# A change to a kernel

A Trainium2 kernel in raw Bass. Each change is traced through the code before it is run; then its result is given, and at the end why.

## The inputs

From the reference program:

~~~python
kernel_name = 'mk_seq_postln_d2_jaxref_r8_f00cc0'
~~~

The reference program's inputs, by name, type and shape:

~~~text
L0_attn_hidden_states: float32 [4, 512, 256]
L0_attn_qkv_w: float32 [6144, 256]
L0_attn_out_w: float32 [256, 2048]
L0_attn_gate_w: float32 [2048, 256]
L0_attn_norm_w: float32 [2048]
L0_ffn_shared_w1: float32 [2, 256, 176]
L0_ffn_shared_b1: float32 [2, 176]
L0_ffn_shared_w2: float32 [2, 176, 256]
L0_ffn_shared_b2: float32 [2, 256]
L0_ffn_routed_w1: float32 [16, 256, 176]
L0_ffn_routed_b1: float32 [16, 176]
L0_ffn_routed_w2: float32 [16, 176, 256]
L0_ffn_routed_b2: float32 [16, 256]
L0_ffn_centroids: float32 [16, 256]
L0_ffn_bias: float32 [16]
L1_attn_W_xproj: float32 [160, 256]
L1_attn_b_xproj: float32 [160]
L1_attn_W_dt: float32 [256, 128]
L1_attn_b_dt: float32 [256]
L1_attn_A_log: float32 [256, 16]
L1_ffn_W_up: float32 [1024, 256]
L1_ffn_b_up: float32 [1024]
L1_ffn_W_down: float32 [128, 1024]
L1_ffn_b_down: float32 [128]
L1_ffn_W_q: float32 [1024, 128]
L1_ffn_keys: float32 [8, 45, 2, 64]
L1_ffn_down_embed: float32 [2048, 128]
L1_ffn_up_embed: float32 [2048, 256]
~~~

## The kernel

This version passes the check below. Parts that the changes do not touch are left out, as marked.

~~~python
import concourse.bass as bass
from concourse import mybir
from contextlib import ExitStack, contextmanager
FP32 = mybir.dt.float32
FP32R = mybir.dt.float32r
BF16 = mybir.dt.bfloat16
U32 = mybir.dt.uint32
I32 = mybir.dt.int32
ALU = mybir.AluOpType
ACT = mybir.ActivationFunctionType
AX = mybir.AxisListType
ds = bass.ds
P = 128
BATCH, SEQ, DM = 4, 512, 256
TOKENS = BATCH * SEQ
TILES = TOKENS // P
BLK = 512
NBLK = TOKENS // BLK
KD = DM // P
LN_EPS = 1e-5
ONE_BITS = 0x3F80
def wait_apart(eng, sem, value, passed):
    eng.wait_ge(sem, value)
    eng.sem_inc(passed, 1)
def need(eng, sem, value):
    if not (isinstance(value, int) and value <= 0):
        eng.wait_ge(sem, value)
def need_apart(eng, sem, value, passed):
    if isinstance(value, int):
        need(eng, sem, value)
    else:
        wait_apart(eng, sem, value, passed)
class Scope:
# ... lines 34 to 48 left out
    def ps(self, name, shape=(P, 512), dt=FP32):
        return self.ctx.enter_context(self.nc.psum_tensor(f"{self.prefix}_ps_{name}", list(shape), dt))
# ... lines 51 to 85 left out
HEADS, HD = 32, 64
FEAT = HEADS * HD
PAIRS = HEADS // 2
# ... lines 89 to 92 left out
def gate_phase(nc, M, D, G, load_first, cut_first):
    with scope(nc, "gt") as s:
# ... lines 95 to 97 left out
        bank = [s.ps(f"bank{n}") for n in range(4)]
# ... lines 99 to 105 left out
        with nc.Block() as block:
            @block.sync
            def _(sp):
                sp.sem_inc(w_low, HALVES)
# ... lines 110 to 117 left out
            def _(pool):
                with pool.Fori(0, TURNS) as i:
                    for j in range(HALVES):
                        pool.wait_ge(w_loaded[j], i * 16 + 16)
                        wait_apart(pool, product, done(i, BATCH * (j + 1) - 1 - UNITS), M.passed)
                        nc.gpsimd.tensor_copy(wH[j][:, :, :], w[j][:, :, :]).then_inc(w_high, 1)
                        wait_apart(pool, w_high, i * HALVES + j + 1, M.passed)
                        nc.gpsimd.tensor_tensor(wL[j][:, :, :], w[j][:, :, :], wH[j][:, :, :].bitcast(FP32),
                                                ALU.subtract).then_inc(w_low, 1)
                cut_first(pool)
            @block.vector
            def _(dve):
                for b in range(BATCH):
                    t = slice(b * BLK, (b + 1) * BLK)
                    dve.wait_ge(x_high, b + 1)
                    nc.vector.tensor_tensor(M.xL[:, :, t], M.xT[:, :, t], M.xH[:, :, t].bitcast(FP32),
                                            ALU.subtract).then_inc(x_low, 1)
            @block.tensor
            def _(pe):
                pe.sem_inc(product, UNITS)
# ... lines 138 to 154 left out
            def _(act):
                for b in range(BATCH):
                    t = slice(b * BLK, (b + 1) * BLK)
                    nc.scalar.activation(M.xH[:, :, t], M.xT[:, :, t], ACT.Copy).then_inc(x_high, 1)
                act.sem_inc(gate, UNITS)
                with act.Fori(0, TURNS) as i:
                    for j in range(HALVES):
                        for b in range(BATCH):
                            k = j * BATCH + b
                            act.wait_ge(product, done(i, k))
                            nc.scalar.activation(G[:, ds(i * HALVES + j, 1), b * BLK:(b + 1) * BLK],
                                                 bank[k % 4][:, :].unsqueeze(1), ACT.Sigmoid).then_inc(gate, 1)
# ... lines 167 to 182 left out
def attention_phase(nc, M, D, G, squares_sum):
    with scope(nc, "at") as s:
# ... lines 185 to 198 left out
        def load_tables(sp, j, a):
            for to, name in ((tbl[j][:, :], "decay"), (nw[j][:, :], "norm_w")):
                sp.dma_start(to, D[name][ds(a, 1), :, :].rearrange("o p f -> (o p) f")).then_inc(t_loaded[j], 16)
        def load_v(sp, a):
            for j in range(HALVES):
                of = D["qkv_w"][ds(a + j, 1), :, :].rearrange("o p (k f) -> p (o k) f", k=KD)[:, :, 2 * P:3 * P]
                sp.dma_start(wv[:, :, j * P:(j + 1) * P], of).then_inc(wv_loaded, 16)
# ... lines 206 to 257 left out
        with nc.Block() as block:
            @block.sync
            def _(sp):
                with sp.Fori(0, TURNS) as i:
                    wait_apart(sp, q_product, done(i, UNITS - 2) - UNITS, M.passed)
                    load(sp, 0, i * HALVES + HALVES)
                    wait_apart(sp, v_product, v_done(i, BATCH - 1, 1) - UNITS, M.passed)
                    load_v(sp, i * HALVES + HALVES)
                    wait_apart(sp, q_product, done(i, UNITS - 1) - UNITS, M.passed)
                    load(sp, 1, i * HALVES + HALVES + 1)
                    wait_apart(sp, gated, done(i, UNITS - 2), M.passed)
                    load_tables(sp, 0, i * HALVES + HALVES)
                    wait_apart(sp, gated, done(i, UNITS - 1), M.passed)
# ... lines 271 to 273 left out
            def project_v(pe, i, b, half):
                pe.wait_ge(v_ready, v_done(i, b, half) - 1)
                for t in range(2):
                    start = b * BLK + (2 * half + t) * P
                    to = ps_v[:, 2 * t * P:2 * (t + 1) * P]
# ... lines 279 to 284 left out
            def project(pe, i, k):
# ... lines 286 to 292 left out
                for ready, bank, done_sem, col in ((k_ready, ps_k, k_product, P), (q_ready, ps_q, q_product, 0)):
# ... lines 294 to 352 left out
            def _(act):
                for sem in (q_ready, k_ready, v_ready, squared):
                    act.sem_inc(sem, UNITS)
# ... lines 356 to 375 left out
                with act.Fori(0, TURNS) as i:
# ... lines 377 to 383 left out
            def _(dve):
                nc.vector.memset(ps_state[:, :], 0.0).then_inc(zeroed, 1)
                dve.sem_inc(k_decay_ready, UNITS)
                dve.sem_inc(weights_ready, 2 * UNITS)
                dve.sem_inc(state_step, (CHUNKS - 1) * UNITS)
                dve.sem_inc(gated, UNITS)
                with dve.Fori(0, TURNS) as i:
                    for k in range(UNITS):
# ... lines 392 to 396 left out
                        nc.vector.tensor_tensor(
                            k_decayed[:, :, :].rearrange("p t (h e) -> p t h e", h=2),
                            ps_kt[:, 0:(CHUNKS - 1) * P].rearrange("p (t h e) -> p t h e", t=CHUNKS - 1, h=2),
                            t_[:, 3 * P:3 * P + 2].unsqueeze(1).unsqueeze(3).broadcast_to([P, CHUNKS - 1, 2, HD]),
                            ALU.mult).then_inc(k_decay_ready, 1)
                        dve.wait_ge(scores, done(i, k) - UNITS)
                        dve.wait_ge(attended, done(i, k - 1))
                        for h in range(2):
                            nc.vector.tensor_tensor(
                                weights[:, h, :].rearrange("p (t q) -> p t q", t=CHUNKS),
                                ps_score[h][:, :].rearrange("p (t q) -> p t q", t=CHUNKS),
                                t_[:, h * P:(h + 1) * P].unsqueeze(1).broadcast_to([P, CHUNKS, P]),
                                ALU.mult).then_inc(weights_ready, 1)
                        dve.wait_ge(state_product, done(i, k) - UNITS)
                        nc.vector.tensor_copy(state[:, 0, :], ps_state[:, 0:P]).then_inc(state_step, 1)
                        for t in range(1, CHUNKS - 1):
                            dve.wait_ge(state_step, done(i, k - 1, CHUNKS - 1) + t)
                            nc.vector.scalar_tensor_tensor(state[:, t, :], state[:, t - 1, :],
                                                           t_[:, 3 * P + 2:3 * P + 3],
                                                           ps_state[:, t * P:(t + 1) * P],
                                                           ALU.mult, ALU.add).then_inc(state_step, 1)
                        dve.wait_ge(squared, done(i, k))
                        g = G[:, ds(i * HALVES + j, 1), b * BLK:(b + 1) * BLK]
                        nc.vector.scalar_tensor_tensor(g, ps_out[:, :].unsqueeze(1), nw[j][:, 0:1], g,
                                                       ALU.mult, ALU.mult).then_inc(gated, 1)
            @block.gpsimd
            def _(pool):
                nc.gpsimd.memset(squares_sum[:, :], 0.0).then_inc(summed, 1)
                pool.wait_ge(summed, 1)
                pool.sem_inc(summed, UNITS - 1)
                pool.sem_inc(q_decay_ready, UNITS)
                pool.sem_inc(attended, UNITS)
                with pool.Fori(0, TURNS) as i:
                    for k in range(UNITS):
# ... lines 431 to 435 left out
                        nc.gpsimd.tensor_tensor(q_decayed[:, :, :],
                                                qT[n][:, P:BLK].rearrange("p (t q) -> p t q", t=CHUNKS - 1),
                                                tbl[j][:, 2 * P:3 * P].unsqueeze(1).broadcast_to([P, CHUNKS - 1, P]),
                                                ALU.mult).then_inc(q_decay_ready, 1)
# ... lines 440 to 447 left out
class Residual:
    TPB = BLK // P
    def __init__(self, nc, M, s, residual):
        self.nc, self.M, self.residual = nc, M, residual
        self.y = s.sb("branch", [P, KD, BLK])
        self.bank = [s.ps(f"turned{n}") for n in range(KD)]
        self.turned = s.sem("turned")
        self.added = s.sem("added")
    def tensor(self, pe, i, y_sem, y_value, y=None):
        y = self.y if y is None else y
        nc = self.nc
        pe.wait_ge(y_sem, y_value)
        pe.wait_ge(self.added, i * KD + KD)
        for t in range(self.TPB):
            for c in range(KD):
                last = nc.tensor.transpose(self.bank[t // 2][:, (t % 2) * DM + c * P:(t % 2) * DM + (c + 1) * P],
                                           y[:, c, t * P:(t + 1) * P], self.M.ident[:, :])
            if t % 2:
                last.then_inc(self.turned, 1)
    def vector(self, dve, i, stats=True):
        for h in range(KD):
            x = self.M.x[:, ds(i * self.TPB + 2 * h, 2), :]
            dve.wait_ge(self.turned, i * KD + h + 1)
            self.nc.vector.scalar_tensor_tensor(x, x, float(self.residual),
                                                self.bank[h][:, :].rearrange("p (t d) -> p t d", t=2),
# ... lines 473 to 479 stand in the diff
                                    self.M.x[:, n, :].rearrange("p o d -> p (o d)")
                                    ).then_inc(self.M.norm_sems["stat"], 1)
NORM_SEMS = ("stat", "aggregate", "spread", "root", "scale", "normed", "turned")
def layernorm_phase(nc, M, out=None, stats_ready=True):
    GROUP = 4
    GROUPS = TILES // GROUP
    with scope(nc, f"ln{M.norms}") as s:
        before_t, before_g = M.norms * TILES, M.norms * GROUPS
        M.norms += 1
        mv = s.sb("mv", [P, TILES, 2])
        var = s.sb("var", [P, TILES])
        rstd = s.sb("rstd", [P, TILES])
        banks = [s.ps(f"bank{n}") for n in range(8)]
        stat, aggregate, spread, root, scale, normed, turned = (M.norm_sems[n] for n in NORM_SEMS)
        def tiles(g):
            return range(g * GROUP, (g + 1) * GROUP)
        def part(g):
            return slice(g * GROUP, (g + 1) * GROUP)
        with nc.Block() as block:
            @block.vector
            def _(dve):
                def spreads(g):
                    if not stats_ready:
                        for t in tiles(g):
                            nc.vector.bn_stats(M.stats[:, t, :], M.x[:, t, :]).then_inc(stat, 1)
                    for t in tiles(g):
                        dve.wait_ge(stat, before_t + t + 1)
                        nc.vector.bn_aggr(mv[:, t, :], M.stats[:, t, :]).then_inc(aggregate, 1)
# ... lines 508 to 510 left out
                def normalize(g):
                    dve.wait_ge(root, before_g + g + 1)
                    nc.vector.reciprocal(rstd[:, part(g)], rstd[:, part(g)]).then_inc(scale, 1)
                    dve.wait_ge(scale, before_g + g + 1)
                    for t in tiles(g):
                        nc.vector.tensor_scalar(M.x[:, t, :], M.x[:, t, :], mv[:, t, 0:1], rstd[:, t:t + 1],
                                                ALU.subtract, ALU.mult).then_inc(normed, 1)
# ... lines 518 to 523 left out
            def _(act):
                def copies(g):
                    for t in range(g * GROUP, (g + 1) * GROUP, 2):
                        act.wait_ge(turned, before_t + t + 2)
                        nc.scalar.activation(M.xT[:, :, t * P:(t + 2) * P],
                                             banks[t // 2][:, :].rearrange("p (k t) -> p k t", k=KD), ACT.Copy)
# ... lines 530 to 543 left out
                                banks[t // 2][:, c * DM + (t % 2) * P:c * DM + (t % 2 + 1) * P],
                                M.x[:, t, c * P:(c + 1) * P], M.ident[:, :])
                        last.then_inc(turned, 1)
            @block.sync
            def _(sp):
                if out is not None:
                    rows = out.rearrange("b s d -> (b s) d").rearrange("(n p) d -> p n d", p=P)
                    for g in range(GROUPS):
                        sp.wait_ge(normed, before_t + (g + 1) * GROUP)
                        sp.dma_start(rows[:, part(g), :], M.x[:, part(g), :]).then_inc(M.stored, 16)
                    sp.wait_ge(M.stored, GROUPS * 16)
def projection_phase(nc, M, D, G, squares_sum):
    with scope(nc, "pr") as s:
        wo, woL = s.sb_both("wo", [P, PAIRS, DM])
        woH = M.xL[:, :, :].rearrange("p k t -> p (k t)").rearrange("p (a d) -> p a d", a=PAIRS)
        inv = squares_sum
        NG = 3
# ... lines 561 to 568 stand in the diff
        G_high, G_low, used = s.sem_cleared("G_high"), s.sem_cleared("G_low"), s.sem_cleared("used")
# ... lines 570 to 577 stand in the diff
                for n in range(LOADS):
                    part = slice(n * PAIRS // LOADS, (n + 1) * PAIRS // LOADS)
                    sp.dma_start(wo[:, part, :], D["out_w"].rearrange("(a p) d -> p a d", p=P)[:, part, :]
                                 ).then_inc(wo_loaded[n], 16)
                sp.dma_start(M.x[:, :, :], D["x"].rearrange("(n p) d -> p n d", p=P)).then_inc(x_loaded, 16)
            @block.gpsimd
            def _(pool):
                for a in range(PAIRS):
                    pool.wait_ge(wo_loaded[a * LOADS // PAIRS], 16)
                    nc.gpsimd.tensor_copy(woH[:, a, :], wo[:, a, :]).then_inc(wo_high, 1)
                    pool.wait_ge(wo_high, a + 1)
                    nc.gpsimd.tensor_tensor(woL[:, a, :], wo[:, a, :], woH[:, a, :].bitcast(FP32), ALU.subtract
# ... lines 590 to 612 stand in the diff
                for n in range(NBLK):
# ... lines 614 to 648 stand in the diff
EXPERTS = ROUTED + SHARED
PARTS = 3
FTILES = -(-EXPERTS * FF // P)
LOADS = 5
FPL = FTILES // LOADS
CUT_EARLY = 4
def gate_segments(f):
    rows, r = [], f * P
    while r < (f + 1) * P:
        if r < EXPERTS * FF:
            e, end = r // FF, min((r // FF + 1) * FF, (f + 1) * P)
            rows.append((r - f * P, end - f * P, e, 1))
        elif r < EXPERTS * (FF + 1):
            end = EXPERTS * (FF + 1)
            rows.append((r - f * P, end - f * P, 0, EXPERTS))
        else:
            end = (f + 1) * P
# ... lines 666 to 668 left out
def router_phase(nc, M, gates, D, load_weights, cut_weights):
    with scope(nc, "ro") as s:
# ... lines 671 to 679 left out
        ps_scoreT, ps_score = s.ps("scoreT"), s.ps("score")
        ps_turned = [s.ps(f"turned{n}") for n in range(NBLK)]
# ... lines 682 to 684 left out
        with nc.Block() as block:
# ... lines 686 to 694 left out
            def _(pe):
                pe.wait_ge(loaded, 32)
                for c in range(KD):
                    for n in range(NBLK):
# ... lines 699 to 712 left out
            def _(act):
                act.wait_ge(product, 1)
                nc.scalar.activation(scoreT[:, :], ps_scoreT[:, :], ACT.Sigmoid).then_inc(squashed, 1)
                for n in range(NBLK):
                    b = slice(n * BLK, (n + 1) * BLK)
                    act.wait_ge(turned, n + 1)
                    nc.scalar.activation(gT[:, b], ps_turned[n][0:EXPERTS, :], ACT.Copy).then_inc(copied, 1)
                    act.wait_ge(copied, n + 1)
                    nc.scalar.dma_start(gates[:, b], gT[:, b]).then_inc(stored, 16)
                act.wait_ge(stored, NBLK * 16)
            @block.vector
            def _(dve):
# ... lines 725 to 729 left out
                by_block = [P, NBLK, BLK // P, ROUTED]
                nc.vector.tensor_tensor(
                    score[:, :, :].rearrange("p (n t) e -> p n t e", n=NBLK),
                    ps_score[:, :].rearrange("p (t n e) -> p n t e", n=NBLK, e=LANE)[:, :, :, 0:ROUTED],
                    bias[:, :].unsqueeze(1).unsqueeze(1).broadcast_to(by_block), ALU.add).then_inc(step, 1)
# ... lines 735 to 742 left out
                nc.vector.tensor_tensor(kept[:, :, :], kept[:, :, :], score[:, :, :], ALU.mult).then_inc(step, 1)
# ... lines 744 to 750 left out
                nc.vector.tensor_tensor(g[:, :, 0:ROUTED], kept[:, :, :], wide(total[:, :].unsqueeze(2)),
                                        ALU.mult).then_inc(g_ready, 1)
def experts_phase(nc, M, D):
    with scope(nc, "mo") as s:
        gates = nc.dram_tensor("mo_gates", (EXPERTS, TOKENS), FP32).ap()
# ... lines 756 to 769 left out
        def cut_weights(pool, tiles):
            for f in tiles:
# ... lines 772 to 776 left out
                nc.gpsimd.tensor_tensor(w1L[:, :, fs], w1[:, :, fs], w1H[:, :, fs].bitcast(FP32), ALU.subtract
# ... lines 778 to 785 left out
        NG = 5
# ... lines 787 to 799 left out
        gate_loaded = [s.sem(f"gate_loaded{n}") for n in range(NG)]
        gated_ready, used = s.sem("gated_ready"), s.sem("used")
        product, y_ready = s.sem("product"), s.sem("y_ready")
        res = Residual(nc, M, s, 2.0)
# ... lines 804 to 808 left out
        with nc.Block() as block:
            @block.sync
            def _(sp):
                sp.dma_start(b1[:, :], D["b1"]).then_inc(small_loaded, 16)
                with sp.Fori(0, NBLK) as i:
                    for f in range(FTILES):
                        wait_apart(sp, gated_ready, done(i, f - NG), M.passed)
                        for p0, p1, e, n in gate_segments(f):
                            of = gates[e:e + n, ds(i * BLK, BLK)]
                            of = of if n > 1 else of.rearrange("o t -> (o t)").partition_broadcast(p1 - p0)
                            sp.dma_start(gate[f % NG][p0:p1, :], of).then_inc(gate_loaded[f % NG], 16)
            @block.tensor
            def _(pe):
                pe.sem_inc(used, FTILES)
                pe.wait_ge(small_loaded, 16)
                with pe.Fori(0, NBLK) as i:
                    pe.wait_ge(x_low, i + 1)
                    for f in range(FTILES + 2):
# ... lines 827 to 839 left out
                        if f >= 2:
                            g = f - 2
                            pe.wait_ge(low_ready, done(i, g))
                            for d in range(KD):
                                of = slice(d * P, (d + 1) * P)
# ... lines 845 to 850 left out
                            last.then_inc(used, 1)
# ... lines 852 to 856 left out
            def _(act):
                act.sem_inc(relu_ready, FTILES)
                act.sem_inc(high_ready, FTILES)
                act.sem_inc(y_ready, KD)
# ... lines 861 to 864 left out
                def high(i, f):
                    act.wait_ge(gated_ready, done(i, f))
                    act.wait_ge(used, done(i, f - NH))
                    nc.scalar.activation(gatedH[f % NH][:, :], gated[f % 2][:, :], ACT.Copy).then_inc(high_ready, 1)
                with act.Fori(0, NBLK) as i:
# ... lines 870 to 877 left out
                    act.wait_ge(used, done(i, FTILES - 1))
                    for d in range(KD):
                        nc.scalar.activation(res.y[:, d, :], acc[d][:, :], ACT.Copy).then_inc(y_ready, 1)
            @block.vector
            def _(dve):
                dve.sem_inc(gated_ready, FTILES)
                dve.sem_inc(low_ready, FTILES)
                dve.sem_inc(res.added, KD)
# ... lines 886 to 890 left out
                def low(i, f):
                    dve.wait_ge(high_ready, done(i, f))
                    nc.vector.tensor_tensor(gatedL[f % NH][:, :], gated[f % 2][:, :], gatedH[f % NH][:, :].bitcast(FP32),
                                            ALU.subtract).then_inc(low_ready, 1)
                with dve.Fori(0, NBLK) as i:
                    for f in range(FTILES):
                        dve.wait_ge(relu_ready, done(i, f))
                        dve.wait_ge(gate_loaded[f % NG], loads(i, f))
                        dve.wait_ge(low_ready, done(i, f - 2))
                        nc.vector.tensor_tensor(gated[f % 2][:, :], hidden[f % 2][:, :], gate[f % NG][:, :],
                                                ALU.mult).then_inc(gated_ready, 1)
# ... lines 902 to 905 left out
STATES, DT_RANK = 16, 128
# ... lines 907 to 914 left out
def step_phase(nc, M, D, dt, dtx, bc_parts, decay):
    with scope(nc, "dt") as s:
# ... lines 917 to 946 left out
        with nc.Block() as block:
            @block.sync
            def _(sp):
                for to, of in ((wx[:, :, :], D["wx"].rearrange("(k p) r -> p k r", p=P)), (wdt[:, :], D["wdt"]),
# ... lines 951 to 953 left out
                    sp.dma_start(to, of).then_inc(loaded, 16)
            @block.tensor
            def _(pe):
                pe.wait_ge(loaded, LOADED)
                with pe.Fori(0, NBLK) as i:
                    for to, cols, sem, free in ((ps_rank[:, :], slice(0, DT_RANK), rank_product, rank_ready),
# ... lines 960 to 972 left out
            def _(act):
                act.sem_inc(rank_ready, 1)
                act.sem_inc(bc_ready, 1)
                act.wait_ge(loaded, LOADED)
                nc.scalar.activation(decay[:, :, :], decay[:, :, :], ACT.Exp).then_inc(a_step, 1)
                with act.Fori(0, NBLK) as i:
# ... lines 979 to 988 left out
                    for d in range(KD):
                        act.wait_ge(size_ready, i * KD + d + 1)
                        act.wait_ge(dt_step, last_step(i, d, 3))
                        nc.scalar.activation(e[d][:, :], size[d][:, :], ACT.Exp, scale=-1.0).then_inc(e_ready, 1)
# ... lines 993 to 997 left out
            def _(dve):
                dve.sem_inc(dt_step, KD * VS + 1)
                dve.wait_ge(a_step, 1)
                nc.vector.tensor_scalar(decay[:, :, :], decay[:, :, :], -1.0, None, ALU.mult).then_inc(a_step, 1)
                dve.wait_ge(loaded, LOADED)
                dve.sem_inc(bc_kept, 1)
                with dve.Fori(0, NBLK) as i:
# ... lines 1005 to 1007 left out
                    wait_apart(dve, bc_ready, i + 2, M.passed)
# ... lines 1009 to 1011 left out
                    nc.vector.tensor_tensor(rest[:, :], bc[:, :], high[:, :], ALU.subtract).then_inc(bc_step, 1)
                    wait_apart(dve, bc_step, i * 4 + 2, M.passed)
# ... lines 1014 to 1016 left out
                    nc.vector.tensor_tensor(rest2[:, :], rest[:, :], mid[:, :], ALU.subtract).then_inc(bc_step, 1)
                    wait_apart(dve, bc_step, i * 4 + 4, M.passed)
                    keep(2, rest2).then_inc(bc_kept, 1)
                    for d in range(KD):
# ... lines 1021 to 1027 left out
                        nc.vector.scalar_tensor_tensor(lost[d][:, :], one_e[d][:, :], 1.0, e[d][:, :],
                                                       ALU.subtract, ALU.subtract).then_inc(dt_step, 1)
# ... lines 1030 to 1037 left out
            def _(pool):
                with pool.Fori(0, NBLK) as i:
                    for d in range(KD):
                        wait_apart(pool, dt_step, step(i, d, VS), M.passed)
                        t = ds(i * BLK, BLK)
                        nc.gpsimd.tensor_tensor(dtx[:, d:d + 1, t], dt[:, d:d + 1, t], M.xT[:, d:d + 1, t], ALU.mult)
def scan_phase(nc, M, D):
# ... lines 1045 to 1047 left out
    with scope(nc, "sc") as s:
# ... lines 1049 to 1052 left out
        M.state_rows = s.sb("state_rows", [PARTS * BC, BC * P], BF16)
# ... lines 1054 to 1066 left out
        turned, added = s.sem("turned"), s.sem("added")
# ... lines 1068 to 1077 left out
        with nc.Block() as block:
            @block.tensor
            def _(pe):
# ... lines 1081 to 1083 left out
                def gather_y(g):
                    i, n = g // STATES, g % STATES
                    if n == 0 and i:
                        pe.wait_ge(added, i * KD)
# ... lines 1088 to 1118 left out
            def _(act):
# ... lines 1120 to 1125 left out
                def copy_b(g):
# ... lines 1127 to 1129 left out
                    nc.scalar.activation(bs[g % BSS][:, :], ps_b[:, :], ACT.Copy).then_inc(b_ready, 1)
                for g in range(AHEAD):
                    copy_b(g)
                for g in range(LANES):
# ... lines 1134 to 1137 left out
                    for d in range(KD):
                        if g >= 2:
                            act.wait_ge(scanned, (g - 2) * KD + d + 1)
                        nc.scalar.activation(a[g % 2][d][:, :], dt[:, d, tokens(g)], ACT.Exp,
                                             scale=decay[:, d, g % STATES:g % STATES + 1]).then_inc(a_ready, 1)
# ... lines 1143 to 1153 left out
            def _(dve):
                def scan(g, d):
# ... lines 1156 to 1160 left out
                    nc.vector.tensor_tensor_scan(h[g % 2][:, d, :], a[g % 2][d][:, :], bx[g % BXS][:, d, :], 0.0,
                                                 ALU.mult, ALU.add).then_inc(scanned, 1)
# ... lines 1163 to 1170 left out
                def residual(i):
                    for k in range(KD):
                        x = M.x[:, i * 4 + 2 * k:i * 4 + 2 * k + 2, :]
                        dve.wait_ge(turned, i * KD + k + 1)
                        nc.vector.tensor_tensor(x, x, ps_y[:, k * BLK:(k + 1) * BLK].rearrange("p (t d) -> p t d", t=2),
                                                ALU.add).then_inc(added, 1)
                    dve.wait_ge(added, (i + 1) * KD)
                    for t in range(i * 4, i * 4 + 4):
                        nc.vector.bn_stats(M.stats[:, t, :], M.x[:, t, :]).then_inc(M.norm_sems["stat"], 1)
# ... lines 1180 to 1196 left out
TWIN = P // 2
HALF_TWIN = TWIN // 2
QUARTERS = 4
QT = TWIN // QUARTERS
# ... lines 1201 to 1205 left out
    return np.repeat(np.arange(P, dtype=np.float32), 2)
# ... lines 1207 to 1220 left out
def private_phase(nc, M, D, h, wk, wu, wd, bu, bd, load_tables):
    with scope(nc, "pv") as s:
# ... lines 1223 to 1232 left out
        with nc.Block() as block:
            @block.sync
            def _(sp):
                for to, of in ((wq[:, :, :], D["w_q"]), (keys[:, :, :], D["keys"])):
                    sp.dma_start(to, of).then_inc(keys_loaded, 16)
                for to, of in ((wu[:, :, :], D["w_up"].rearrange("(k p) c -> p k c", p=P)), (bu[:, :], D["b_up"]),
                               (wd[:, :, :], D["w_down"].rearrange("(m p) r -> p m r", p=P)), (bd[:, :], D["b_down"])):
                    sp.dma_start(to, of).then_inc(up_loaded, 16)
# ... lines 1241 to 1277 left out
def retrieval_phase(nc, M, D):
    with scope(nc, "re") as s:
# ... lines 1280 to 1291 left out
        def load_tables(sp):
            for to, of in ((rows[:, :, :].rearrange("p g t -> p (g t)"), D["rows"].bitcast(BF16).partition_broadcast(P)),
# ... lines 1294 to 1300 left out
                sp.dma_start(to, of).then_inc(tables_loaded, 16)
# ... lines 1302 to 1354 left out
        S = {n: s.sem(n) for n in names}
# ... lines 1356 to 1359 left out
        def after(eng, name, count):
            if count > 0:
                eng.wait_ge(S[name], count)
        def cut_order(j, n):
            return (j // 2) * 2 * PARTS + n * 2 + j % 2 + 1
        with nc.Block() as block:
# ... lines 1366 to 1377 left out
            def _(pe):
# ... lines 1379 to 1405 left out
                def turn(T):
# ... lines 1407 to 1409 left out
                    for half in range(2):
                        to = slice(half * TWIN, (half + 1) * TWIN)
# ... lines 1412 to 1415 left out
                    for half in range(2):
                        to = slice(half * TWIN, (half + 1) * TWIN)
# ... lines 1418 to 1434 left out
                def select(T, c):
                    after(pe, "pull", T * QUARTERS + 2 * c + 2)
                    for k in range(2 * JQ):
                        j = c * 2 * JQ + k
                        for half in range(2):
                            of = slice(half * TWIN, (half + 1) * TWIN)
# ... lines 1441 to 1527 left out
            def _(act):
# ... lines 1529 to 1544 left out
                def copy_turned(T):
                    after(act, "turned", T + 1)
                    after(act, "zs_ready", T - 1)
                    nc.scalar.activation(splitT[T % 2][:, :, :].rearrange("p n t -> p (n t)"), ps_turned[:, 0:2 * TWIN],
                                         ACT.Copy).then_inc(S["turned_ready"], 1)
# ... lines 1550 to 1557 left out
                def copy_scores(T):
                    after(act, "sim_read", T)
                    for m in range(2):
                        after(act, "sim_product", T * 2 + m + 1)
                        nc.scalar.activation(sim[:, m * RHEADS:(m + 1) * RHEADS, :].rearrange("p a k -> p (a k)"),
                                             misc[m][:, 0:RHEADS * KEYS], ACT.Copy).then_inc(S["sim_ready"], 1)
# ... lines 1564 to 1568 left out
                def silu(T):
# ... lines 1570 to 1573 left out
                    nc.scalar.activation(c_parts[:, 0, :], c_whole[:, :], ACT.Copy).then_inc(S["c_ready"], 1)
# ... lines 1575 to 1607 left out
            def _(dve):
# ... lines 1609 to 1626 left out
                def marks(T):
                    after(dve, "b_spread", (T + 1) * 16)
                    after(dve, "gathered", T * QUARTERS)
                    for q in range(QUARTERS):
                        of = slice(q * QT, (q + 1) * QT)
# ... lines 1632 to 1638 left out
                def weigh(T):
                    dve.wait_ge(S["of_a_ready"], T + 1)
                    for c in range(2):
                        after(dve, "selected", T * 2 + c + 1)
                        t = slice(c * HALF_TWIN, (c + 1) * HALF_TWIN)
                        nc.vector.tensor_tensor(masked[:, :, t], lane(c).rearrange("p (t a) -> p a t", a=ROWS),
                                                of_a[:, :, t], ALU.mult).then_inc(S["masked_ready"], 1)
# ... lines 1646 to 1648 left out
                    nc.vector.tensor_tensor(zs[:, :], zs[:, :], wT[T % 2][:, :], ALU.mult).then_inc(S["zs_ready"], 1)
                def cut(T):
# ... lines 1651 to 1660 left out
                    for c in range(2):
                        t = slice(c * HALF_TWIN, (c + 1) * HALF_TWIN)
                        for half in range(2):
                            p = slice(half * TWIN, (half + 1) * TWIN)
                            last = nc.vector.tensor_tensor(
                                spread[p, :, half * ROWS:(half + 1) * ROWS, t],
                                of_a[p, :, t].unsqueeze(1).broadcast_to(shape),
                                c_parts[p, :, t].unsqueeze(2).broadcast_to(shape), ALU.mult)
# ... lines 1669 to 1674 left out
                def places_of(T):
# ... lines 1676 to 1680 left out
                    nc.vector.tensor_tensor(
                        cand[:, :, :, :],
                        both[:, :, 0, :].unsqueeze(3).broadcast_to([P, RHEADS, K_HEAD, K_HEAD]),
                        both[:, :, 1, :].unsqueeze(2).broadcast_to([P, RHEADS, K_HEAD, K_HEAD]), ALU.add)
# ... lines 1685 to 1687 left out
                def bests(T):
# ... lines 1689 to 1694 left out
                    nc.vector.tensor_tensor(soft[:, :, :], best[:, :, :],
                                            best[:, :, 0:1].broadcast_to([P, RHEADS, K_HEAD]), ALU.subtract
# ... lines 1697 to 1701 left out
                def look_up(T):
# ... lines 1703 to 1708 left out
                    then(nc.vector.tensor_tensor(hit[:, :, :, :],
                                                 pair16[:, :, :].unsqueeze(2).broadcast_to([P, 2, K_HEAD, SLOTS]),
                                                 places[:, :, :].unsqueeze(1).broadcast_to([P, 2, K_HEAD, SLOTS]),
                                                 ALU.is_equal))
                    now()
                    then(nc.vector.tensor_tensor(found[:, :, :, :].rearrange("p a i (h k) -> p (a i) h k", h=RHEADS),
                                                 hit[:, :, :, :].rearrange("p a i (h k) -> p (a i) h k", h=RHEADS),
                                                 place16[:, :, :, :].rearrange("p a i h -> p (a i) h").unsqueeze(3)
                                                 .broadcast_to([P, 2 * K_HEAD, RHEADS, K_HEAD]), ALU.mult))
# ... lines 1718 to 1724 left out
                    then(nc.vector.scalar_tensor_tensor(e[:, :], xy[:, 0, :], float(KEYS), xy[:, 1, :], ALU.mult, ALU.add))
# ... lines 1726 to 1732 left out
                def normalize(T):
# ... lines 1734 to 1738 left out
                    nc.vector.tensor_tensor(w[T % 2][:, :, :], soft[:, :, :],
                                            total[:, :].unsqueeze(2).broadcast_to([P, RHEADS, K_HEAD]), ALU.mult
                                            ).then_inc(S["w_ready"], 1)
                def keep_h(piece):
                    after(dve, "h_used", piece + 1)
                    after(dve, "h_kept", piece)
                    of = h[:, (1 + piece // 4) * BLK:(2 + piece // 4) * BLK]
                    if piece % 4 == 0:
                        last = nc.vector.tensor_scalar(of, ps_turned[:, :], bd[:, 0:1], None, ALU.add)
                    else:
                        last = nc.vector.tensor_tensor(of, ps_turned[:, :], of, ALU.add)
                    last.then_inc(S["h_kept"], 1)
                def add_out(T):
                    after(dve, "out_product", T + 1)
                    nc.vector.tensor_tensor(M.x[:, T, :], ps_out[:, 0:DM], M.x[:, T, :], ALU.add
                                            ).then_inc(S["added"], 1)
# ... lines 1755 to 1778 left out
def build(nc, D):
    M = Memory()
    M.norms = 0
    with scope(nc, "all") as s:
        M.xT, M.xL = s.sb_both("xT", [P, KD, TOKENS])
        M.x, xH = s.sb_both("x", [P, TILES, DM])
        M.xH = xH[:, :, :].rearrange("p n d -> p (n d)").rearrange("p (k t) -> p k t", k=KD)
        M.ident = s.sb("ident", [P, P])
        M.passed = s.sem("passed")
        M.norm_sems = {n: s.sem(f"norm_{n}") for n in NORM_SEMS}
        M.stored = s.sem("stored")
        M.stats = s.sb("stats", [P, TILES, 6])
        M.ident16 = s.sb("ident16", [P, P], BF16)
        with scope(nc, "g") as g:
            M.ones = g.sb("ones", [P, P])
            load_phase(nc, M, D)
            G = g.sb("gated", [P, PAIRS, TOKENS])
# ... lines 1796 to 1802 stand in the diff
        layernorm_phase(nc, M)
        retrieval_phase(nc, M, D)
        layernorm_phase(nc, M, D["out"], stats_ready=False)
def kernel(**inputs):
    import numpy as np
    import concourse.bacc as bacc
    from concourse.bass_utils import run_bass_kernel_spmd as run
    I = {k: np.asarray(v) for k, v in inputs.items()}
    x = I["L0_attn_hidden_states"].reshape(TOKENS, DM)
    qkv = I["L0_attn_qkv_w"].reshape(PAIRS, 2, 3, HD, DM)
    qkv = qkv.transpose(0, 4, 2, 1, 3).reshape(PAIRS, KD, P, 3 * P).transpose(0, 2, 1, 3)
    gate = I["L0_attn_gate_w"].reshape(PAIRS, P, KD, P).transpose(0, 3, 2, 1)
    A = dict(
        x=x, xT=x.T,
        qkv_w=np.pad(qkv.reshape(PAIRS, P, KD * 3 * P), ((0, HALVES), (0, 0), (0, 0))),
        gate_w=gate.reshape(PAIRS, P, KD * P),
        norm_w=np.pad(I["L0_attn_norm_w"].reshape(PAIRS, P, 1), ((0, HALVES), (0, 0), (0, 0))),
# ... lines 1820 to 1857 left out
    for name, a in A.items():
        a = np.ascontiguousarray(a)
        arrays[f"in_{name}_dram"] = a
        D[name] = nc.dram_tensor(f"in_{name}_dram", a.shape, mybir.dt.from_np(a.dtype),
                                 kind="ExternalInput").ap()
    D["out"] = nc.dram_tensor("out_0_dram", (BATCH, SEQ, DM), FP32, kind="ExternalOutput").ap()
# ... lines 1864 to 1866 left out
~~~

## The check

Each version is built for the chip and then run in the instruction-level simulator with its race detector on. The run must end, and the outputs must be finite and agree with the reference within bounds. A version can fail by a data race, a semaphore race, a deadlock, NaN or inf, wrong values, a read of memory that it has not written, or a refusal by the build. The simulator fills memory that was never written with NaN and refuses most reads of bytes that still belong to an earlier tile.

## Change 1, to the kernel above

~~~diff
--- before.py
+++ after.py
@@ -473,7 +473,10 @@
                                                 ALU.mult, ALU.add).then_inc(self.added, 1)
         if not stats:
             return
-        wait_apart(dve, self.added, i * KD + 2 * KD, self.M.passed)
+        if isinstance(i, int):
+            dve.wait_ge(self.added, i * KD + 2 * KD)
+        else:
+            wait_apart(dve, self.added, i * KD + 2 * KD, self.M.passed)
         for t in range(self.TPB):
             n = ds(i * self.TPB + t, 1)
             self.nc.vector.bn_stats(self.M.stats[:, n, :].rearrange("p o s -> p (o s)"),
@@ -561,8 +564,8 @@
         GH = [s.sb(f"GH{n}", [P, BLK], FP32R) for n in range(NG)]
         GL = [s.sb(f"GL{n}", [P, BLK], FP32R) for n in range(NG)]
         eps = s.sb("eps", [P, 1])
-        bank = [s.ps(f"bank{n}") for n in range(KD)]
         ps_sum = [s.ps(f"sum{n}") for n in range(NBLK)]
+        bank = [[s.ps(f"bank{n}") for n in range(KD)], ps_sum[0:KD]]
         LOADS = 4
         wo_loaded, x_loaded = [s.sem_cleared(f"wo_loaded{n}") for n in range(LOADS)], s.sem_cleared("x_loaded")
         wo_high, wo_low = s.sem_cleared("wo_high"), s.sem_cleared("wo_low")
@@ -570,8 +573,10 @@
         ready, summed, rooted, inverted = s.sem_cleared("ready"), s.sem_cleared("summed"), s.sem_cleared("rooted"), s.sem_cleared("inverted")
         scaled = s.sem_cleared("scaled")
         res = Residual(nc, M, s, 1.0)
-        def reused(i, a):
-            return i * PAIRS + (PAIRS + 1) + (a - NG if a else -1)
+        FLIP, ADD = 2, 5
+        def reuse(eng, i, a):
+            if i * PAIRS + a >= NG:
+                eng.wait_ge(used, i * PAIRS + a - NG + 1)
         with nc.Block() as block:
             @block.sync
             def _(sp):
@@ -590,23 +595,28 @@
                                             ).then_inc(wo_low, 1)
             @block.tensor
             def _(pe):
-                pe.sem_inc(used, PAIRS)
                 for n in range(NBLK):
                     nc.tensor.matmul(ps_sum[n][:, :], M.ones[:, :], squares_sum[:, n * BLK:(n + 1) * BLK],
                                      start=True, stop=True).then_inc(summed, 1)
-                with pe.Fori(0, NBLK) as i:
-                    pe.wait_ge(scaled, i * KD + KD)
+                for i in range(NBLK):
+                    if i == 1:
+                        pe.wait_ge(rooted, NBLK)
+                    if i >= 2:
+                        pe.wait_ge(scaled, (i - 1) * KD)
+                    to = bank[i % 2]
                     for a in range(PAIRS):
                         pe.wait_ge(wo_low, a + 1)
                         pe.wait_ge(G_low, i * PAIRS + a + 1)
                         for d in range(KD):
                             of = slice(d * P, (d + 1) * P)
-                            nc.tensor.matmul(bank[d][:, :], woH[:, a, of], GH[a % NG][:, :], start=(a == 0), stop=False)
-                            nc.tensor.matmul(bank[d][:, :], woH[:, a, of], GL[a % NG][:, :], start=False, stop=False)
-                            last = nc.tensor.matmul(bank[d][:, :], woL[:, a, of], GH[a % NG][:, :],
+                            nc.tensor.matmul(to[d][:, :], woH[:, a, of], GH[a % NG][:, :], start=(a == 0), stop=False)
+                            nc.tensor.matmul(to[d][:, :], woH[:, a, of], GL[a % NG][:, :], start=False, stop=False)
+                            last = nc.tensor.matmul(to[d][:, :], woL[:, a, of], GH[a % NG][:, :],
                                                     start=False, stop=(a == PAIRS - 1))
                         last.then_inc(used, 1)
-                    res.tensor(pe, i, scaled, i * KD + 2 * KD)
+                        if i and a == FLIP:
+                            res.tensor(pe, i - 1, scaled, i * KD)
+                res.tensor(pe, NBLK - 1, scaled, NBLK * KD)
             @block.scalar
             def _(act):
                 act.wait_ge(ready, 1)
@@ -614,35 +624,38 @@
                     act.wait_ge(summed, n + 1)
                     nc.scalar.activation(inv[:, n * BLK:(n + 1) * BLK], ps_sum[n][:, :], ACT.Sqrt, scale=1.0 / FEAT,
                                          bias=eps[:, 0:1]).then_inc(rooted, 1)
-                with act.Fori(0, NBLK) as i:
+                for i in range(NBLK):
                     for a in range(PAIRS):
-                        wait_apart(act, used, reused(i, a), M.passed)
-                        nc.scalar.activation(GH[a % NG][:, :].unsqueeze(1), G[:, a:a + 1, ds(i * BLK, BLK)], ACT.Copy
+                        reuse(act, i, a)
+                        nc.scalar.activation(GH[a % NG][:, :], G[:, a, i * BLK:(i + 1) * BLK], ACT.Copy
                                              ).then_inc(G_high, 1)
             @block.vector
             def _(dve):
+                def scale(i):
+                    dve.wait_ge(inverted, i * 4 + 4)
+                    dve.wait_ge(used, (i + 1) * PAIRS)
+                    for d in range(KD):
+                        nc.vector.tensor_tensor(res.y[:, d, :], bank[i % 2][d][:, :], inv[:, i * BLK:(i + 1) * BLK],
+                                                ALU.mult).then_inc(scaled, 1)
                 nc.vector.memset(eps[:, :], 1e-5).then_inc(ready, 1)
-                dve.sem_inc(scaled, KD)
                 dve.sem_inc(res.added, KD)
-                with dve.Fori(0, NBLK) as i:
-                    of_block = inv[:, ds(i * BLK, BLK)]
-                    wait_apart(dve, rooted, i + 1, M.passed)
+                for i in range(NBLK):
+                    dve.wait_ge(rooted, i + 1)
                     for a in range(PAIRS):
                         if a % 4 == 3:
-                            quarter = inv[:, ds(i * BLK + a // 4 * P, P)]
+                            quarter = inv[:, i * BLK + a // 4 * P:i * BLK + (a // 4 + 1) * P]
                             nc.vector.reciprocal(quarter, quarter).then_inc(inverted, 1)
-                        wait_apart(dve, used, reused(i, a), M.passed)
-                        wait_apart(dve, G_high, i * PAIRS + a + 1, M.passed)
-                        nc.vector.tensor_tensor(GL[a % NG][:, :].unsqueeze(1), G[:, a:a + 1, ds(i * BLK, BLK)],
-                                                GH[a % NG][:, :].unsqueeze(1).bitcast(FP32), ALU.subtract
-                                                ).then_inc(G_low, 1)
-                    wait_apart(dve, inverted, i * 4 + 4, M.passed)
-                    wait_apart(dve, used, (i + 2) * PAIRS, M.passed)
-                    for d in range(KD):
-                        nc.vector.tensor_tensor(res.y[:, d, :], bank[d][:, :], of_block, ALU.mult
-                                                ).then_inc(scaled, 1)
-                    dve.wait_ge(x_loaded, 16)
-                    res.vector(dve, i, stats=False)
+                        reuse(dve, i, a)
+                        dve.wait_ge(G_high, i * PAIRS + a + 1)
+                        nc.vector.tensor_tensor(GL[a % NG][:, :], G[:, a, i * BLK:(i + 1) * BLK],
+                                                GH[a % NG][:, :].bitcast(FP32), ALU.subtract).then_inc(G_low, 1)
+                        if i and a == FLIP:
+                            scale(i - 1)
+                        if i and a == ADD:
+                            dve.wait_ge(x_loaded, 16)
+                            res.vector(dve, i - 1)
+                scale(NBLK - 1)
+                res.vector(dve, NBLK - 1)
 ROUTED, SHARED, FF = 16, 2, 176
 LANE = P // NBLK
 TOP_K = 4
@@ -1796,7 +1809,7 @@
             squares_sum = g.sb("squares_sum", [P, TOKENS])
             attention_phase(nc, M, D, G, squares_sum)
             projection_phase(nc, M, D, G, squares_sum)
-        layernorm_phase(nc, M, stats_ready=False)
+        layernorm_phase(nc, M)
         experts_phase(nc, M, D)
         layernorm_phase(nc, M)
         scan_phase(nc, M, D)
~~~

### Trace

1. Hunks in the diff's order.
- `Residual.vector`: an integer `i` now gets a plain `wait_ge` on `added`; other values keep `wait_apart`.
- `projection_phase` banks: `bank` becomes two pairs, two fresh banks and `ps_sum[0:KD]`.
- `reused` goes; `FLIP, ADD = 2, 5` and `reuse(eng, i, a)` arrive, touching `used` as guard of `GH`/`GL`.
- TensorE: the starting `sem_inc(used, PAIRS)` goes, the loop is unrolled, waits on `rooted` and `scaled` change, and `res.tensor` for block i-1 sits inside block i.
- ScalarE: unrolled, `reuse` before each `GH` write.
- VectorE: `scale(i)`, unrolled loop, `reuse` before each `GL` write, scaling and residual of block i-1 placed inside block i.
- `build`: the first `layernorm_phase` uses `stats_ready=True`.

2. PSUM space. Before: `KD` = 2 banks, 4 `ps_sum` banks, 2 `turned` banks in `Residual`, in total 8. After: `bank` makes 2 new ones and reuses `ps_sum[0]` and `ps_sum[1]`; still 8. The Trainium skill gives 8 banks of 2 KiB per partition, so the sum fits exactly.

3. Are the two bank pairs safe to write? Block 0 writes the fresh pair and needs no wait. Block 1 writes `ps_sum[0:2]`; `pe.wait_ge(rooted, NBLK)` asks for 4, which means all four Sqrt reads of `ps_sum` are complete. Block 2 returns to pair 0 and waits `scaled >= (2-1)*2 = 2`, that is both multiplications of `scale(0)`. Block 3 waits for 4, both of `scale(1)`. The initial `dve.sem_inc(scaled, KD)` is gone, so the counts match. This place holds.

4. `scale` and the residual. `scale(0)` runs in block 1 after a = 2. It waits `inverted >= 4` (four reciprocals at a = 3, 7, 11, 15 of block 0) and `used >= 16` (all of block 0, since `used` now starts from zero). TensorE then does `res.tensor(pe, 0, scaled, 2)`, with `added >= 0*2+2`, met by `dve.sem_inc(res.added, KD)`. `res.vector(dve, 0)` waits `turned` at 1 and 2. For block 1: TensorE waits `scaled >= 4` and `added >= 4`, the latter reached after block 0's two additions. `scale(1)` overwrites `res.y` only after `res.vector(dve, 0)` has waited for `turned >= 2`, so the transposes have read it. The last block: `scaled >= 8`, `added >= 8`, with 2 + 6 increments. Consistent.

5. Can the engines wait in a circle at FLIP? TensorE at block 1 finishes a = 2, then waits for `scaled >= 2`. VectorE has issued `GL` for a = 2 before `scale(0)`, and `scale(0)` needs only `inverted >= 4` and `used >= 16`, both already given by block 0. VectorE's `res.vector` at a = 5 needs `turned`, which follows from the transposes after a = 2; meanwhile `GL` for a = 5 asks `used >= 16+5-3+1 = 19`, which TensorE's a = 2 gives before the transposes. No cycle.

6. The first `GH`/`GL` uses. With `NG = 3` and `i*PAIRS + a < 3` there is no wait, and slots 0, 1, 2 are fresh. At flat index 3, slot 0, the wait is `used >= 1`: index 0 is done, and it was the slot's last user. At index 15 (a = 15, slot 15 % 3 = 0) the wait is `used >= 13`, so index 12, the slot's last user, is done. Within block 0 the guard is right, because the slot `a % NG` equals the flat index modulo 3.

7. Does the guard stay right over the block border? The slot is still chosen by `a % NG`, while `reuse` counts the flat index `i*PAIRS + a`. `PAIRS` is 16 and 16 % 3 = 1, so the two drift apart. Block 1, a = 0: slot 0, flat index 16. The wait is `eng.wait_ge(used, 16 - 3 + 1)`, that is 14, which says that index 13 is done. But the last user of slot 0 is index 15, which needs `used >= 16`. Index 13 used slot 1. So two units of slack are missing.

8. Is this border closed by something else? On ScalarE the preceding line is the `GH[0]` write of index 15, with no wait for consumers after it. When `used` reaches 14, ScalarE may write `GH[0]` for index 16. At that time TensorE may be in index 14 and has yet to read `GH[0]` for index 15 in `woH ... GH[a % NG]` and `woL ... GH[a % NG]`. VectorE reads `GH[0]` too, for `GL` of index 15; `G_high >= 16` orders that read after the write of index 15 but not before the overwrite of index 16. `used >= 14` needs only `G_low >= 14`, so it does not imply that read either. Both pairs stay unordered.

9. `GL` has the same hole. VectorE for index 16 waits `used >= 14` and `G_high >= 17`, then writes `GL[0]`. TensorE's read of `GL[0]` for index 15 comes after its increment to 15 and is not covered. No `scale` call lies between these two on VectorE, since `scale(0)` only comes after a = 2, so its `used >= 16` arrives too late.

10. Did the removed formula cover it? `reused(1, 0)` was 16 + 17 - 1 = 32 with a start of 16, that is 16 real units: the whole of block 0. So the old count gave a = 0 its special case, and the new one drops it. For a = 1 in block 1 (slot 1, index 17) the wait is 15, last user index 13: covered. For a = 2 (slot 2, index 18) it is 16, last user 14: covered. The hole is only a = 0, and it returns at blocks 2 and 3: index 32 waits for 30 while slot 0's last user is index 31, needing 32.

11. Remaining places. `stats_ready=True` at the first norm: `res.vector` now runs with its default `stats`, making 4 `bn_stats` per block and 16 in all, in tile order, for `stat` at `before_t + t + 1` with `before_t = 0`. The statistics read `M.x` after `added >= i*2+4`, both additions of that block plus the initial 2. `M.x` is loaded under `x_loaded >= 16`, first waited at block 1 a = 5, before any residual. The int branch only drops a `passed` increment. The plain `G[:, a, ...]` operands keep the same bytes. Nothing further found.

12. Weighing. The build meets no new illegal operand, and no cycle exists. The first fault met is at flat index 16: `GH[0]` overwritten with no order against the VectorE and TensorE reads of index 15, and `GL[0]` against TensorE's. The missing order does not depend on the schedule, so the race detector should report it whatever the timing. Wrong sums could follow as well, but a race is forecast as the first failure.

Verdict before the run: it fails with a data race (chance of passing: 3 in 100).

### Result

The version failed with a data race.

~~~text
RaceCondition: Single-core race (core 0)
WRITE(pr_sb_GH0) without proper synchronization with prior op READ(pr_sb_GH0) which is DVE instruction #474, but this WRITE is only synchronized with DVE instructions through #471.
Prior Instruction I-2485 : DVE TensorTensor wait:S[pr_G_high]>=16 out=[dt.float32r@pr_sb_GL0_set:[[512, 128], [1, 512]]] in=[dt.float32@g_sb_gated_set+30720:[[32768, 128], [1, 512]], dt.float32@pr_sb_GH0_set:[[512, 128], [1, 512]]] op=AluOpType.subtract  update:S[pr_G_low]++1
Current Instruction I-2337 : ACT Activation wait:S[pr_used]>=14 out=[dt.float32r@pr_sb_GH0_set:[[512, 128], [1, 512]]] in=[dt.float32@g_sb_gated_set+512:[[32768, 128], [1, 512]], 0, 1, 0] func=ActivationFunctionType.Copy  update:S[pr_G_high]++1
~~~

## Trying a fix

Steps 7, 8 and 10 found it. The current ACT write of GH0 waits `S[pr_used]>=14`; the prior DVE read (#474, `S[pr_G_high]>=16`) is index 15, and sync reaches only #471. At `a == 0`, `reuse` must demand `i * PAIRS`, which mends GH0 and GL0 together.

~~~diff
--- before.py
+++ after.py
@@ -577,5 +577,5 @@
         def reuse(eng, i, a):
             if i * PAIRS + a >= NG:
-                eng.wait_ge(used, i * PAIRS + a - NG + 1)
+                eng.wait_ge(used, i * PAIRS + (a - NG + 1 if a else 0))
         with nc.Block() as block:
             @block.sync
~~~

The waits at block starts become 16, 32 and 48, so the last TensorE and VectorE uses of slot 0 come first. All other slots already had enough. No deadlock follows: TensorE finishes a block from `G_low` counts given before the border, and the scaling it needs at `FLIP` lies in the same block, already issued. The remaining risk is a second fault behind this race, perhaps in the newly enabled statistics or left-out lines. Chance of passing: 90 in 100.

The patched version passed the check.

The pass confirms that waits of 16, 32 and 48 close the race and that the check finds no other fault behind it; it was not run on a chip. The patch cures the fault and keeps the change. At each border slot 0 waits for the whole previous block, which is exactly what `a % NG` asks for, since the block's last index used that slot. Choosing slots by flat index is the other place to mend. The forecast's "already issued" is too strong: `scale(i - 1)` is issued only after a = 2 and may still be ahead when TensorE waits.

## Why change 1 failed

A reuse wait must count the last use of the very buffer about to be written, unless something else already orders that use. The rule comes from the code: slots restart at each block through `a % NG`, and 15 and 0 both give slot 0. Before the change, the `-1` branch of `reused` held that border. The Trainium skill's architecture page calls unsynchronised access by independent engines a real hazard, so a chip could subtract or multiply overwritten data (not run).

The trace in hindsight. The forecast of a data race was right. Step 7 decided it, step 8 named the reported pair, and step 10 found the special case that the removed formula had held. The message shows only the `GH` pair with VectorE; the TensorE pairs and the `GL` hole of step 9 follow from the same count. The patched version restores the wait for the whole previous block at a = 0, which orders them all. It keeps the bank pairs, the `FLIP`/`ADD` placement and the norm change, and its pass fits what steps 2 to 5 and 11 cleared.

To carry over. When a loop is unrolled and a ring buffer's reuse wait becomes a flat count, check that the slot uses that same flat index: where the ring length does not divide the inner count, test the first use of every slot after each outer border.
